# A change to a kernel

A Trainium2 kernel in Tile for eight cores. Each change is traced through the code before it is run; then its result is given, and at the end why.

## The inputs

From the reference program:

~~~python
kernel_name = 'mk_xattn_ffn_d1_seqx_r8_f24907'
~~~

The reference program's inputs, by name, type and shape, before any split over the cores:

~~~text
x: bfloat16 [32, 64, 128]
ctx_1024: bfloat16 [32, 64, 128]
L0_xattn_W_Q: bfloat16 [16, 128, 8]
L0_xattn_W_K: bfloat16 [16, 128, 8]
L0_xattn_W_V: bfloat16 [16, 128, 8]
L0_xattn_g_w: bfloat16 [128, 128]
L0_xattn_g_b: bfloat16 [128]
L0_xattn_out_w: bfloat16 [128, 128]
L0_xattn_out_b: bfloat16 [128]
L0_ffn_Wg: bfloat16 [128, 8]
L0_ffn_bg: bfloat16 [8]
L0_ffn_W1: bfloat16 [8, 128, 512]
L0_ffn_b1: bfloat16 [8, 512]
L0_ffn_W2: bfloat16 [8, 512, 128]
L0_ffn_b2: bfloat16 [8, 128]
~~~

## The kernel

This version passes the check below.

~~~python
import numpy as np
import ml_dtypes
import concourse.bass as bass
from concourse import mybir
F32 = mybir.dt.float32
F32R = mybir.dt.float32r
BF16 = mybir.dt.bfloat16
F16 = mybir.dt.float16
ALU = mybir.AluOpType
ACT = mybir.ActivationFunctionType
AX = mybir.AxisListType
ET = mybir.EngineType
SIM_SCALE = 32.0
GN_EPS = 1e-5 * SIM_SCALE * SIM_SCALE
LN_EPS = 1e-5
RANKS = [list(range(8))]
def input_shard_spec():
    axes = ("core_a", "core_b", "hbm")
    return {"x": (axes, None, None), "ctx_1024": (axes, None, None)}
def _tables():
    L, D, H = 64, 8, 16
    base = (np.arange(0, D, 2) + 0.4 * D) / (1.4 * D)
    power = (np.arange(-(L // 2), L - L // 2) / 512.0)[:, None]
    scale = base[None, :] ** power
    inv_freq = 1.0 / 10000.0 ** (np.arange(D // 2) / (D // 2))
    ang = np.arange(L)[:, None] * inv_freq[None, :]
    sin, cos = np.sin(ang), np.cos(ang)
    gam = 1.0 - np.exp(np.linspace(np.log(1.0 / 32.0), np.log(1.0 / 512.0), H))
    n = np.arange(L)
    decay = gam[:, None] ** (n[None, :] - 32)
    sign = np.tile([-1.0, 1.0], D // 2)[:, None]
    def expand(tab, dec, sgn=1.0):
        t = np.repeat(tab, 2, axis=-1).T * sgn
        return (t[None] * dec[:, None, :]).reshape(H * D, L)
    cq = expand(cos * scale, decay) * SIM_SCALE
    sq = expand(sin * scale, decay, sign) * SIM_SCALE
    ck = expand(cos / scale, 1.0 / decay)
    sk = expand(sin / scale, 1.0 / decay, sign)
    p = np.arange(128)
    mask4 = ((p[:, None] // 8) % 4 == np.arange(4)[None, :])
    f32 = np.concatenate([ck, sk, cq, sq, mask4], axis=1).astype(np.float32)
    causal = (n[None, :] >= (p % 64)[:, None]).astype(np.float64)
    blk = (p[:, None] // 8 == p[None, :] // 8) / 8.0
    cen = np.eye(128) - 1.0 / 128
    bf = lambda a: np.ascontiguousarray(a.astype(ml_dtypes.bfloat16)).view(np.float32)
    hf = lambda a: np.ascontiguousarray(a.astype(np.float16)).view(np.float32)
    late = np.concatenate([hf(causal), bf(blk), bf(cen)], axis=1)
    return f32, late
def kernel(tc, ins, outs):
    nc = tc.nc
    out = outs[0]
    tab_np, late_np = _tables()
    tab_d = nc.inline_tensor(tab_np, name="tabs")
    late_d = nc.inline_tensor(late_np, name="late")
    with (
        tc.sbuf_pool(name="const", bufs=1) as cp,
        tc.sbuf_pool(name="hbuf", bufs=8) as hp,
        tc.psum_pool(name="big", bufs=4) as big,
        tc.psum_pool(name="med", bufs=2) as med,
        tc.psum_pool(name="xps", bufs=1) as xps,
        tc.psum_pool(name="dps", bufs=1) as dps,
        tc.manual_schedule(engines={ET.PE, ET.DVE, ET.Activation, ET.Pool, ET.SP}),
    ):
        def sb(shape, dt, name):
            return cp.tile(shape, dt, name=name)
        x_sb = sb([128, 2, 128], BF16, "x_sb")
        c_sb = sb([128, 2, 128], BF16, "c_sb")
        w48 = sb([80, 128, 8], BF16, "w48")
        vx = sb([128, 16, 64], F16, "vx")
        id_b = sb([128, 128], BF16, "id_b")
        id_h = sb([128, 128], F16, "id_h")
        one_b = sb([128, 128], BF16, "one_b")
        tabs = sb([128, tab_np.shape[1]], F32, "tabs_s")
        late = sb([128, late_np.shape[1]], F32, "late_s")
        gow = sb([128, 2, 128], BF16, "gow")
        rows = sb([1, 128], BF16, "rows")
        bgb = sb([128, 8], BF16, "bgb")
        gb2 = sb([128, 2], F32, "gb2")
        colb = sb([128, 2], BF16, "colb")
        wg = sb([128, 8], BF16, "wg")
        w1r = sb([8, 512], BF16, "w1r")
        neg_d = nc.dram_tensor("neg_row", [8, 512], BF16)
        b2 = sb([128, 128], BF16, "b2")
        mwp = [sb([128, 128], F16, f"mwp{t}") for t in range(2)]
        w1 = sb([128, 8, 512], BF16, "w1")
        w2 = sb([128, 8, 4, 128], BF16, "w2")
        wz = sb([128, 128], BF16, "wz")
        nc.vector.memset(wz[:], 0.0)
        nc.vector.memset(vx[:], 0.0)
        nc.vector.memset(b2[:], 0.0)
        for t in range(2):
            nc.vector.memset(mwp[t][:], 0.0)
        x_d = ins["x"].rearrange("(t b) n d -> (b n) t d", t=2)
        c_d = ins["ctx_1024"].rearrange("(t b) n d -> (b n) t d", t=2)
        w1_d = ins["L0_ffn_W1"].rearrange("e d h -> d e h")
        w2_d = ins["L0_ffn_W2"].rearrange("e (p c) d -> p e c d", c=4)
        nc.sync.dma_start(out=x_sb[:], in_=x_d)
        nc.scalar.dma_start(out=c_sb[:], in_=c_d)
        nc.gpsimd.dma_start(out=w48[32:48], in_=ins["L0_xattn_W_Q"][:])
        nc.sync.dma_start(out=w48[0:16], in_=ins["L0_xattn_W_K"][:])
        nc.scalar.dma_start(out=w48[64:80], in_=ins["L0_xattn_W_V"][:])
        nc.scalar.preload_act_table_set("natural_log_exp_and_others")
        nc.sync.dma_start(out=tabs[:], in_=tab_d[:])
        nc.sync.dma_start(out=w1r[:], in_=ins["L0_ffn_W1"][:, 127, :])
        nc.sync.dma_start(out=gow[:, 0, :], in_=ins["L0_xattn_g_w"][:])
        nc.sync.dma_start(out=late[:], in_=late_d[:])
        nc.sync.dma_start(out=gow[:, 1, :], in_=ins["L0_xattn_out_w"][:])
        nc.gpsimd.memset(one_b[:], 1.0)
        for ident in (id_b, id_h):
            nc.gpsimd.affine_select(
                out=ident[:], in_=one_b[:], compare_op=ALU.is_equal, fill=0.0, base=0,
                pattern=[[-1, 128]], channel_multiplier=1,
            )
        causal = late[:, 0:32].bitcast(F16)
        cen = late[:, 96:160].bitcast(BF16)
        epst = sb([128, 2], F32, "epst")
        nc.gpsimd.memset(epst[:, 0:1], GN_EPS)
        nc.gpsimd.memset(epst[:, 1:2], LN_EPS)
        nhalf = sb([128, 1], F32, "nhalf")
        nc.gpsimd.memset(nhalf[:], -0.5)
        ones = sb([1, 128], BF16, "ones")
        nc.gpsimd.memset(ones[:], 1.0)
        avg_f = sb([128, 128], BF16, "avg_f")
        nc.gpsimd.memset(avg_f[:], 1.0 / 128)
        nc.gpsimd.dma_start(out=colb[:, 0:1], in_=ins["L0_xattn_g_b"][:].unsqueeze(1))
        nc.gpsimd.dma_start(out=colb[:, 1:2], in_=ins["L0_xattn_out_b"][:].unsqueeze(1))
        nc.gpsimd.dma_start(out=rows[:], in_=ins["L0_xattn_out_b"][:].unsqueeze(0))
        nc.gpsimd.tensor_copy(gb2[:, 0:1], colb[:, 0:1])
        nc.gpsimd.tensor_scalar(gb2[:, 1:2], colb[:, 0:1], -1.0, None, ALU.mult)
        xx = xps.tile([128, 256], F32, name="xx")
        dz = [None]
        def warm(k, n=128):
            for _ in range(k):
                nc.tensor.matmul(dz[0][:, 0:n], wz[:], wz[:, 0:n], start=True, stop=True)
        dz[0] = big.tile([128, 512], F32, name="dz", tag="z")
        warm(20)
        mv1 = sb([128, 2, 2], F32, "mv1")
        st1 = sb([128, 2, 6], F32, "st1")
        for t in range(2):
            nc.vector.bn_stats(st1[:, t], x_sb[:, t, :])
        for t in range(2):
            nc.vector.bn_aggr(mv1[:, t], st1[:, t])
        xn2T = sb([128, 2, 128], BF16, "xn2T")
        nc.gpsimd.memset(xn2T[96:128], 1.0)
        nc.sync.dma_start(out=w1[0:127, 0:4], in_=w1_d[0:127, 0:4])
        def negate():
            nc.vector.tensor_scalar(w1r[:], w1r[:], -1.0, None, ALU.mult)
            nc.sync.dma_start(out=neg_d[:], in_=w1r[:])
            nc.sync.dma_start(out=w1[0:127, 4:8], in_=w1_d[0:127, 4:8])
            nc.sync.dma_start(out=w1[127:128], in_=ins["L0_ffn_b1"][:].unsqueeze(0))
            nc.sync.dma_start(out=w2[:, 0:4], in_=w2_d[:, 0:4])
            nc.sync.dma_start(out=wg[:], in_=ins["L0_ffn_Wg"][:])
            nc.sync.dma_start(out=b2[0:8], in_=ins["L0_ffn_b2"][:])
            nc.sync.dma_start(out=bgb[:], in_=ins["L0_ffn_bg"][:].unsqueeze(0).to_broadcast([128, 8]))
        def fold(q):
            nc.gpsimd.dma_start(
                out=w1[0:127, 4 * q : 4 * q + 4],
                in_=neg_d[4 * q : 4 * q + 4].unsqueeze(0).to_broadcast([127, 4, 512]),
                accum_op=ALU.add,
            )
            if q == 1:
                nc.gpsimd.memset(w2[0:1, 4, 0, 0:2], 0.0)
                nc.sync.dma_start(out=w2[:, 4:8], in_=w2_d[:, 4:8])
        r1 = sb([128, 2], F32, "r1")
        nc.scalar.activation(r1[:], mv1[:, :, 1], ACT.Ln, bias=epst[:, 1:2])
        nc.scalar.activation(r1[:], r1[:], ACT.Exp, scale=-0.5)
        wT = {}
        def w_evac(ps, name):
            w = sb([128, 16, 8], BF16, f"w_{name}")
            r = sb([128, 16, 4, 2], BF16, f"wr_{name}")
            v = ps[:].rearrange("p e m -> p m e")
            vr = v.rearrange("p m (i two) -> p m i two", two=2)
            nc.scalar.copy(w[:], v)
            wT[name] = (w, r)
            for two in range(2):
                nc.scalar.copy(r[:, :, :, two], vr[:, :, :, 1 - two])
        def wsl(i):
            return w48[32 * i : 32 * i + 16], id_b[32 * i : 32 * i + 16, 32 * i : 32 * i + 16]
        wk_ps = big.tile([128, 8, 16], BF16, name="wk_ps", tag="z")
        wq_ps = big.tile([128, 8, 16], BF16, name="wq_ps", tag="z")
        wv_ps = big.tile([128, 9, 16], F32, name="wv_ps", tag="z")
        ctwo_ps = big.tile([128, 2, 128], BF16, name="ctwo_ps", tag="z")
        (wk_in, idk), (wq_in, idq), (wv_in, idv) = wsl(0), wsl(1), wsl(2)
        for t in range(2):
            nc.tensor.transpose(ctwo_ps[:, t, :], c_sb[:, t, :], id_b[:])
        for e in range(8):
            nc.tensor.transpose(wk_ps[:, e, :], wk_in[:, :, e], idk)
            nc.tensor.transpose(wq_ps[:, e, :], wq_in[:, :, e], idq)
        for e in range(8):
            nc.tensor.matmul(wv_ps[:, e, :], wv_in[:, :, e], idv, start=True, stop=True)
        cT = sb([128, 4, 2, 64], BF16, "cT")
        xn = sb([128, 2, 128], F16, "xn")
        nc.vector.tensor_copy(cT[:, :, 0, :], ctwo_ps[:].rearrange("p t (b n) -> p (t b) n", b=2))
        for t in range(2):
            nc.vector.tensor_scalar(
                xn[:, t], x_sb[:, t, :], mv1[:, t, 0:1], r1[:, t : t + 1], ALU.subtract, ALU.mult
            )
        w_evac(wk_ps, "k")
        w_evac(wq_ps, "q")
        xc = sb([128, 128], F32R, "xc")
        id_r = sb([128, 128], F32R, "id_r")
        id_f = sb([128, 128], F32, "id_f")
        kps = [med.tile([128, 256], F32, name="kps0", tag="m"), None]
        nc.tensor.matmul(kps[0][:], wT["k"][0][:], cT[:, :, 0, :], start=True, stop=True)
        xnT = sb([128, 2, 128], F16, "xnT")
        xp = med.tile([128, 2, 128], F16, name="xt_ps", tag="m")
        for t in range(2):
            nc.tensor.transpose(xp[:, t, :], xn[:, t], id_h[:])
        nc.scalar.copy(xnT[:], xp[:])
        kps[1] = big.tile([128, 256], F32, name="kps1", tag="z")
        nc.tensor.matmul(kps[1][:], wT["k"][1][:], cT[:, :, 0, :], start=True, stop=True)
        qps = [
            med.tile([128, 256], F32, name="qps0", tag="m"),
            dps.tile([128, 256], F32, name="qps1", tag="d"),
        ]
        for i in range(2):
            nc.tensor.matmul(qps[i][:], wT["q"][i][:], xnT[:], start=True, stop=True)
        for e in range(8):
            nc.tensor.matmul(wv_ps[:, 8, :], wv_in[:, :, e], idv, start=e == 0, stop=e == 7)
        gow_ps = med.tile([128, 3, 128], F32, name="gow_ps", tag="m")
        vps = med.tile([128, 4, 128], F32, name="vps", tag="m")
        nc.tensor.matmul(gow_ps[:, 0, :], gow[:, 0, :], id_b[:], start=True, stop=True)
        wgo = sb([128, 2, 128], BF16, "wgo")
        woc = sb([128, 128], F16, "woc")
        wv = sb([128, 16, 8], F16, "wv")
        wvf = sb([128, 8, 16], F32, "wvf")
        wvm = sb([128, 16], F32, "wvm")
        def wv_centre():
            nc.scalar.copy(wvf[:], wv_ps[:, 0:8, :])
            nc.scalar.mul(wvm[:], wv_ps[:, 8, :], -0.125)
            nc.gpsimd.tensor_tensor(
                wv[:], wvf[:].rearrange("p e m -> p m e"), wvm[:].unsqueeze(2).to_broadcast([128, 16, 8]), ALU.add
            )
        def tab(i):
            return tabs[:, 64 * i : 64 * i + 64].unsqueeze(1).to_broadcast([128, 2, 64])
        ka = [sb([128, 2, 64], F32, f"ka{t}") for t in range(2)]
        kb = [sb([128, 2, 64], F32, f"kb{t}") for t in range(2)]
        kk = [sb([128, 2, 64], F16, f"kk{t}") for t in range(2)]
        kexp = sb([128, 4, 4, 64], F16, "kexp")
        q_ab = [sb([128, 4, 64], F16, f"q_{i}") for i in range(2)]
        kv_ = [p[:].rearrange("p (b n) -> p b n", b=4) for p in kps]
        qv_ = [p[:].rearrange("p (b n) -> p b n", b=4) for p in qps]
        def kmul(i, t):
            nc.vector.tensor_tensor((ka, kb)[i][t][:], kv_[i][:, 2 * t : 2 * t + 2], tab(i), ALU.mult)
        def kadd(t):
            nc.vector.tensor_tensor(kk[t][:], ka[t][:], kb[t][:], ALU.add)
        def qmul(i, t):
            nc.vector.tensor_tensor(
                q_ab[i][:, 2 * t : 2 * t + 2], qv_[i][:, 2 * t : 2 * t + 2], tab(2 + i), ALU.mult
            )
        def kex(t, hh, eng):
            dst = kexp[:, 2 * t : 2 * t + 2, hh, :]
            m = tabs[:, 256 + hh : 257 + hh]
            if eng is nc.scalar:
                nc.scalar.mul(dst, kk[t][:], m)
            else:
                eng.tensor_scalar(dst, kk[t][:], m, None, ALU.mult)
        negate()
        kmul(0, 0)
        kmul(0, 1)
        kmul(1, 0)
        kadd(0)
        kmul(1, 1)
        kex(0, 3, nc.gpsimd)
        nc.gpsimd.tensor_copy(cT[:, :, 1, :], cT[:, :, 0, :])
        qmul(0, 0)
        qmul(1, 0)
        kex(0, 0, nc.vector)
        kadd(1)
        qmul(0, 1)
        qmul(1, 1)
        kex(1, 0, nc.vector)
        kex(1, 3, nc.vector)
        kex(0, 1, nc.scalar)
        kex(0, 2, nc.scalar)
        wv_centre()
        kex(1, 1, nc.scalar)
        nc.scalar.copy(wgo[:, 0, :], gow_ps[:, 0, :])
        kex(1, 2, nc.scalar)
        gps = dps.tile([128, 256], F32, name="gps", tag="d")
        sig = sb([128, 256], F32, "sig")
        gate = sb([128, 256], F32, "gate")
        def mkgate(t):
            ts = slice(128 * t, 128 * t + 128)
            nc.vector.scalar_tensor_tensor(gate[:, ts], gps[:, ts], gb2[:, 0:1], sig[:, ts], ALU.add, ALU.mult)
        vxv = vx[:].rearrange("p bg (a c) -> p bg a c", c=16)
        vpv = vps[:].rearrange("p b (g pp hh e) -> p (b g) pp hh e", g=4, pp=2, hh=2)
        def vproj():
            for b in range(4):
                nc.tensor.matmul(vps[:, b, :], cT[:, b], wv[:], start=True, stop=True)
        def vxp(hh):
            ps = slice(64 * hh, 64 * hh + 64)
            nc.scalar.copy(vxv[ps, :, 0::3, 8 * hh : 8 * hh + 8], vpv[ps, :, :, hh, :])
        wg32 = sb([128, 8], F32, "wg32")
        blk = late[:, 32:96].bitcast(BF16)
        avg = avg_f
        sims = [sb([128, 4, 2, 2, 64], F16, f"sims{t}") for t in range(2)]
        simr = [sb([128, 4, 64], F16, "simr")]
        def sim(t):
            order = (3, 0, 1, 2)
            sps = {g: big.tile([128, 2, 2, 64], F32, name="sp", tag="z") for g in order}
            steps = [(b, pp, i) for b in range(2) for pp in range(2) for i in range(2)]
            lag = 4
            for k in range(8 + lag):
                for g in order:
                    j = k - lag * (g == order[3])
                    if not 0 <= j < 8:
                        continue
                    b, pp, i = steps[j]
                    rs = slice(32 * g, 32 * g + 32)
                    nc.tensor.matmul(
                        sps[g][:, b, pp, :], kexp[rs, 2 * t + b, 2 * pp : 2 * pp + 2, :],
                        q_ab[i][rs, 2 * t + b], start=i == 0, stop=i == 1,
                    )
            cz = causal.unsqueeze(1).to_broadcast([128, 4, 64])
            for g in order:
                spv = sps[g][:].rearrange("p b q n -> p (b q) n")
                dst = sims[t][:, g].rearrange("p b q n -> p (b q) n")
                if g == 3 and t == 0:
                    nc.scalar.copy(simr[t][:], spv)
                    nc.gpsimd.tensor_tensor(dst, simr[t][:], cz, ALU.mult)
                else:
                    if t == 1 and g == order[3]:
                        mkgate(0)
                    nc.vector.tensor_tensor(dst, spv, cz, ALU.mult)
        rts = [None, None]
        def ret(t):
            rt = med.tile([128, 2, 64], F32, name="rt", tag="m")
            for b in range(2):
                for pp in range(2):
                    for g in range(4):
                        nc.tensor.matmul(
                            rt[32 * g : 32 * g + 32, b, :],
                            vx[:, 8 * t + 4 * b + g, 32 * pp : 32 * pp + 32],
                            sims[t][:, g, b, pp, :],
                            start=pp == 0, stop=pp == 1,
                        )
            rts[t] = rt[:].rearrange("p b n -> p (b n)")
        fold(0)
        sim(0)
        nc.tensor.matmul(gps[:], wgo[:, 0, :], xnT[:], start=True, stop=True)
        nc.scalar.activation(sig[:], gps[:], ACT.Exp, scale=-1.0, bias=gb2[:, 1:2])
        vproj()
        vxp(0)
        vxp(1)
        nc.scalar.activation(sig[:], sig[:], ACT.Ln, bias=1.0)
        nc.gpsimd.tensor_scalar(xc[:], x_sb[:, 0, :], mv1[:, 0, 0:1], None, ALU.subtract)
        nc.gpsimd.tensor_copy(id_r[:], id_h[:])
        fold(1)
        nc.gpsimd.tensor_copy(id_f[:], id_h[:])
        nc.gpsimd.tensor_copy(wg32[:], wg[:])
        nc.scalar.activation(sig[:], sig[:], ACT.Exp, scale=-1.0)
        sim(1)
        dz[0] = big.tile([128, 512], F32, name="dz", tag="z")
        sq = [sb([128, 128], BF16, f"sq{t}") for t in range(3)]
        rg = [sb([128, 128], F32, f"rg{t}") for t in range(2)]
        lv = [sb([128, 128], F32, f"lv{t}") for t in range(3)]
        gg = [sb([128, 128], F16, f"gg{t}") for t in range(2)]
        vp = [None, None, None]
        x1T = [None]
        def gn_b(t):
            vp[t] = (big, big, dps)[t].tile([128, 128], F32, name="vp", tag="zzd"[t])
            nc.tensor.matmul(vp[t][:], blk if t < 2 else avg[:], sq[t][:], start=True, stop=True)
        def gn_c(t):
            b = epst[:, 0:1] if t < 2 else epst[:, 1:2]
            nc.scalar.activation(lv[t][:], vp[t][:], ACT.Ln, bias=b)
            nc.scalar.activation(lv[t][:], lv[t][:], ACT.Exp, scale=-0.5)
        def gn_d(t):
            nc.vector.tensor_tensor(gg[t][:], rg[t][:], lv[t][:], ALU.mult)
        def oproj(t):
            nc.tensor.matmul(
                xx[:, 128 * t : 128 * t + 128], gg[t][:], wgo[:, 1, :],
                start=False, stop=False, skip_group_check=True,
            )
        ret(0)
        nc.scalar.activation(sq[0][:], rts[0], ACT.Square)
        nc.tensor.matmul(gow_ps[:, 1, :], gow[:, 1, :], id_b[:], start=True, stop=True)
        nc.tensor.matmul(gow_ps[:, 2, :], gow[:, 1, :], cen, start=True, stop=True)
        nc.scalar.copy(wgo[:, 1, :], gow_ps[:, 1, :])
        nc.scalar.copy(woc[:], gow_ps[:, 2, :])
        nc.tensor.matmul(
            xx[:].rearrange("p (t d) -> p t d", t=2), id_b[:], x_sb[:],
            start=True, stop=False, skip_group_check=True,
        )
        nc.vector.tensor_tensor(rg[0][:], rts[0], gate[:, 0:128], ALU.mult)
        gn_b(0)
        nc.tensor.matmul(
            xx[:].rearrange("p (t d) -> p t d", t=2), ones[:],
            rows[:].unsqueeze(1).to_broadcast([1, 2, 128]), start=False, stop=False, skip_group_check=True,
        )
        gn_c(0)
        gn_d(0)
        x1T[0] = big.tile([128, 128], F32, name="x1T", tag="z")
        nc.tensor.matmul(x1T[0][:], cen, colb[:, 1:2].to_broadcast([128, 128]), start=True, stop=False)
        nc.tensor.matmul(x1T[0][:], xc[:], id_r[:], start=False, stop=False)
        ret(1)
        nc.scalar.activation(sq[1][:], rts[1], ACT.Square)
        mkgate(1)
        nc.vector.tensor_tensor(rg[1][:], rts[1], gate[:, 128:256], ALU.mult)
        vp[1] = big.tile([128, 128], F32, name="vp", tag="z")
        nc.tensor.matmul(x1T[0][:], woc[:], gg[0][:], start=False, stop=True)
        oproj(0)
        nc.tensor.matmul(vp[1][:], blk, sq[1][:], start=True, stop=True)
        nc.scalar.activation(sq[2][:], x1T[0][:], ACT.Square)
        nc.scalar.activation(lv[1][:], vp[1][:], ACT.Ln, bias=epst[:, 0:1])
        warm(3)
        gn_b(2)
        nc.scalar.activation(lv[2][:], vp[2][:], ACT.Ln, bias=epst[:, 1:2])
        nc.scalar.activation(lv[1][:], lv[1][:], ACT.Exp, scale=-0.5)
        nc.scalar.activation(lv[2][:], lv[2][:], ACT.Exp, scale=-0.5)
        nc.scalar.preload_act_table_set("silu_and_others")
        xn2Tf = sb([128, 2, 128], F32, "xn2Tf")
        mws = [sb([128, 8], F32, f"mw{t}") for t in range(2)]
        accs = [sb([128, 128], F32, f"acc{t}") for t in range(2)]
        mv2 = sb([128, 2], F32, "mv2")
        st2 = sb([128, 6], F32, "st2")
        r2 = sb([128, 1], F32, "r2")
        x2 = sb([128, 128], F32, "x2")
        ls = [None, None]
        def logits_mm(t):
            ls[t] = otile([128, 8], "lg")
            nc.tensor.matmul(ls[t][:], xn2Tf[:, t, :], wg32[:], start=True, stop=True)
        ohs = [sb([128, 8], F32, f"oh{t}") for t in range(2)]
        rws = [sb([128, 1], F32, f"rw{t}") for t in range(2)]
        def router(t):
            l1 = sb([128, 8], F32, f"l1{t}")
            l2 = sb([128, 8], F32, f"l2{t}")
            th = sb([128, 8], F32, f"th{t}")
            mx = sb([128, 1], F32, f"mx{t}")
            den = sb([128, 8], F32, f"den{t}")
            ex = sb([128, 8], F32, f"ex{t}")
            nc.vector.tensor_tensor(l1[:], ls[t][:], bgb[:], ALU.add)
            nc.vector.reduce_max(mx[:], l1[:], axis=AX.X)
            nc.vector.tensor_scalar(ohs[t][:], l1[:], mx[:], None, ALU.is_equal)
            nc.vector.tensor_scalar(l2[:], l1[:], mx[:], None, ALU.subtract)
            yield
            nc.scalar.activation(th[:], l2[:], ACT.Tanh, scale=0.5)
            yield
            nc.vector.tensor_scalar(den[:], th[:], -1.0, 1.0, ALU.mult, ALU.add)
            yield
            nc.vector.reciprocal(den[:], den[:])
            yield
            nc.vector.scalar_tensor_tensor(ex[:], th[:], 1.0, den[:], ALU.add, ALU.mult, accum_out=rws[t][:])
            yield
            nc.vector.reciprocal(rws[t][:], rws[t][:])
            yield
            if t == 0:
                nc.vector.tensor_scalar(mwp[t][:, 0:8], ohs[t][:], rws[t][:], None, ALU.mult)
            else:
                nc.vector.tensor_scalar(mws[t][:], ohs[t][:], rws[t][:], None, ALU.mult)
                nc.gpsimd.tensor_copy(mwp[t][:, 0:8], mws[t][:])
            yield
        nd = [0]
        def otile(shape, name, dt=F32):
            nd[0] += 1
            if nd[0] % 3 == 0:
                return dps.tile(shape, dt, name=name, tag="d")
            return med.tile(shape, dt, name=name, tag="m")
        mwTs = [None, None]
        def bias2a(t):
            mt = otile([128, 128], "mt_ps", F16)
            nc.tensor.transpose(mt[:], mwp[t][:], id_h[:])
            mwTs[t] = sb([128, 128], F16, f"mwT{t}")
            nc.vector.tensor_copy(mwTs[t][:], mt[:])
        def bias2b(t):
            nc.tensor.matmul(
                xx[:, 128 * t : 128 * t + 128], mwTs[t][:], b2[:],
                start=False, stop=True, skip_group_check=True,
            )
        def addx(t, o):
            nc.vector.scalar_tensor_tensor(
                (accs if t else ys)[t][:], accs[t][:], rws[t][:], o, ALU.mult, ALU.add
            )
        ys = [sb([128, 128], BF16, f"y{t}") for t in range(2)]
        zs, hs = {}, {}
        def up(t, e):
            zs[t, e] = big.tile([128, 4, 128], F32, name="z", tag="z")
            for c in range(4):
                nc.tensor.matmul(zs[t, e][:, c, :], w1[:, e, c::4], xn2T[:, t, :], start=True, stop=True)
            h = hp.tile([128, 4, 128], BF16, name="h")
            nc.scalar.activation(h[:], zs[t, e][:], ACT.Silu)
            hs[t, e] = h
        def down(t, e):
            o = otile([128, 128], "o")
            for c in range(4):
                nc.tensor.matmul(o[:], hs[t, e][:, c, :], w2[:, e, c, :], start=c == 0, stop=c == 3)
            mw = (mws if (t, e) >= (1, 3) else ohs)[t][:, e : e + 1]
            if e == 0:
                nc.vector.tensor_scalar(accs[t][:], o[:], mw, None, ALU.mult)
            else:
                dst = ys[t] if (t, e) == (1, 7) else accs[t]
                nc.vector.scalar_tensor_tensor(dst[:], o[:], mw, accs[t][:], ALU.mult, ALU.add)
        every = sb([128, 2, 8, 128], BF16, "every")
        def send(t):
            with tc.collective(replica_groups=RANKS, shared_outs=[every[:, t]], sems=1) as cc:
                (recv,) = cc.sems
                inc = cc.remote_dma_broadcast_einops(
                    every[:, t], ys[t][:], remote_sem=recv, repeat="R p f -> S p R f"
                )
                cc.wait_inc(recv, inc, acquire=[every[:, t]])
            o_d = out.rearrange("(r t b) n d -> t (b n) r d", t=2, b=2)
            nc.sync.dma_start(out=o_d[t], in_=every[:, t])
        warm(9)
        nc.vector.tensor_tensor(xn2T[0:127, 0, :], x1T[0][0:127], lv[2][0:127], ALU.mult)
        nc.vector.tensor_tensor(xn2Tf[:, 0, :], x1T[0][:], lv[2][:], ALU.mult)
        gn_d(1)
        up(0, 0)
        up(0, 1)
        logits_mm(0)
        oproj(1)
        x1b = xx[:, 128:256]
        r0 = router(0)
        r1_ = router(1)
        nc.vector.bn_stats(st2[:], x1b)
        nc.vector.bn_aggr(mv2[:], st2[:])
        nc.vector.tensor_scalar(r2[:], mv2[:, 1:2], LN_EPS, None, ALU.add)
        nc.gpsimd.tensor_tensor(r2[:], r2[:], nhalf[:], ALU.pow)
        next(r0)
        up(0, 2)
        down(0, 0)
        nc.vector.tensor_scalar(x2[:], x1b, mv2[:, 0:1], r2[:], ALU.subtract, ALU.mult)
        up(0, 3)
        next(r0)
        down(0, 1)
        next(r0)
        up(0, 4)
        down(0, 2)
        xp2 = otile([128, 128], "xt2_ps")
        nc.tensor.transpose(xp2[:], x2[:], id_f[:])
        next(r0)
        nc.vector.tensor_copy(xn2Tf[:, 1, :], xp2[:])
        nc.vector.tensor_copy(xn2T[0:127, 1, :], xp2[0:127])
        up(0, 5)
        down(0, 3)
        next(r0)
        logits_mm(1)
        up(0, 6)
        down(0, 4)
        next(r0)
        next(r1_)
        up(0, 7)
        next(r1_)
        down(0, 5)
        next(r0)
        next(r1_)
        up(1, 0)
        down(0, 6)
        next(r1_)
        up(1, 1)
        bias2a(0)
        down(0, 7)
        next(r1_)
        up(1, 2)
        bias2b(0)
        down(1, 0)
        addx(0, xx[:, 0:128])
        send(0)
        next(r1_)
        up(1, 3)
        next(r1_)
        down(1, 1)
        up(1, 4)
        bias2a(1)
        down(1, 2)
        up(1, 5)
        bias2b(1)
        addx(1, xx[:, 128:256])
        down(1, 3)
        up(1, 6)
        down(1, 4)
        up(1, 7)
        down(1, 5)
        down(1, 6)
        down(1, 7)
        send(1)
~~~

## The check

Each version is built for the chip and then run in the instruction-level simulator with its race detector on. The run must end, and the outputs must be finite and agree with the reference within bounds. A version can fail by a data race, a semaphore race, a deadlock, NaN or inf, wrong values, a read of memory that it has not written, or a refusal by the build. The simulator fills memory that was never written with NaN and refuses most reads of bytes that still belong to an earlier tile. Tile gives a tile its slot at its first write; tiles of one tag take their slots in the order in which the code first writes them, while other ready work may be reordered; a deadlock over slots is found when the kernel is built.

## Change 1, to the kernel above

~~~diff
--- before.py
+++ after.py
@@ -358,6 +358,8 @@
         gg = [sb([128, 128], F16, f"gg{t}") for t in range(2)]
         vp = [None, None, None]
         x1T = [None]
+        def pairs(ap):
+            return ap.rearrange("p (b n two) -> p two b n", b=2, two=2)
         def gn_b(t):
             vp[t] = (big, big, dps)[t].tile([128, 128], F32, name="vp", tag="zzd"[t])
             nc.tensor.matmul(vp[t][:], blk if t < 2 else avg[:], sq[t][:], start=True, stop=True)
@@ -369,7 +371,7 @@
             nc.vector.tensor_tensor(gg[t][:], rg[t][:], lv[t][:], ALU.mult)
         def oproj(t):
             nc.tensor.matmul(
-                xx[:, 128 * t : 128 * t + 128], gg[t][:], wgo[:, 1, :],
+                xx[:, 128 * t : 128 * t + 128], pairs(gg[t][:]), wgo[:, 1, :],
                 start=False, stop=False, skip_group_check=True,
             )
         ret(0)
@@ -379,7 +381,7 @@
         nc.scalar.copy(wgo[:, 1, :], gow_ps[:, 1, :])
         nc.scalar.copy(woc[:], gow_ps[:, 2, :])
         nc.tensor.matmul(
-            xx[:].rearrange("p (t d) -> p t d", t=2), id_b[:], x_sb[:],
+            xx[:].rearrange("p (t d) -> p t d", t=2), pairs(id_b[:]), x_sb[:],
             start=True, stop=False, skip_group_check=True,
         )
         nc.vector.tensor_tensor(rg[0][:], rts[0], gate[:, 0:128], ALU.mult)
@@ -392,13 +394,13 @@
         gn_d(0)
         x1T[0] = big.tile([128, 128], F32, name="x1T", tag="z")
         nc.tensor.matmul(x1T[0][:], cen, colb[:, 1:2].to_broadcast([128, 128]), start=True, stop=False)
-        nc.tensor.matmul(x1T[0][:], xc[:], id_r[:], start=False, stop=False)
+        nc.tensor.matmul(x1T[0][:], xc[:], pairs(id_r[:]), start=False, stop=False)
         ret(1)
         nc.scalar.activation(sq[1][:], rts[1], ACT.Square)
         mkgate(1)
         nc.vector.tensor_tensor(rg[1][:], rts[1], gate[:, 128:256], ALU.mult)
         vp[1] = big.tile([128, 128], F32, name="vp", tag="z")
-        nc.tensor.matmul(x1T[0][:], woc[:], gg[0][:], start=False, stop=True)
+        nc.tensor.matmul(x1T[0][:], woc[:], pairs(gg[0][:]), start=False, stop=True)
         oproj(0)
         nc.tensor.matmul(vp[1][:], blk, sq[1][:], start=True, stop=True)
         nc.scalar.activation(sq[2][:], x1T[0][:], ACT.Square)
@@ -490,16 +492,18 @@
             else:
                 dst = ys[t] if (t, e) == (1, 7) else accs[t]
                 nc.vector.scalar_tensor_tensor(dst[:], o[:], mw, accs[t][:], ALU.mult, ALU.add)
-        every = sb([128, 2, 8, 128], BF16, "every")
+        every = sb([64, 2, 8, 2, 128], BF16, "every")
         def send(t):
             with tc.collective(replica_groups=RANKS, shared_outs=[every[:, t]], sems=1) as cc:
                 (recv,) = cc.sems
-                inc = cc.remote_dma_broadcast_einops(
-                    every[:, t], ys[t][:], remote_sem=recv, repeat="R p f -> S p R f"
-                )
+                inc = 0
+                for i in range(2):
+                    inc += cc.remote_dma_broadcast_einops(
+                        every[:, t, :, i], ys[t][64 * i : 64 * i + 64], remote_sem=recv, repeat="R p f -> S p R f"
+                    )
                 cc.wait_inc(recv, inc, acquire=[every[:, t]])
-            o_d = out.rearrange("(r t b) n d -> t (b n) r d", t=2, b=2)
-            nc.sync.dma_start(out=o_d[t], in_=every[:, t])
+            o_d = out.rearrange("(r t b) (n two) d -> t (b n) r (two d)", t=2, b=2, two=2)
+            nc.sync.dma_start(out=o_d[t], in_=every[:, t].rearrange("p r two d -> p r (two d)"))
         warm(9)
         nc.vector.tensor_tensor(xn2T[0:127, 0, :], x1T[0][0:127], lv[2][0:127], ALU.mult)
         nc.vector.tensor_tensor(xn2Tf[:, 0, :], x1T[0][:], lv[2][:], ALU.mult)
~~~

### Trace

**Step 1. The hunks in order.**
- New helper `pairs(ap)`: splits a 128-wide free axis as (b=2, n=32, two=2) and reorders it to (two, b, n).
- `oproj(t)`: stationary operand becomes `pairs(gg[t][:])`. It writes `xx` columns 128t to 128t+127.
- First matmul into `xx`: stationary operand becomes `pairs(id_b[:])`.
- `x1T[0]`: moving operand `id_r` becomes `pairs(id_r[:])`, an F32R operand.
- `x1T[0]`, last matmul: moving operand becomes `pairs(gg[0][:])`.
- `every`: from [128, 2, 8, 128] to [64, 2, 8, 2, 128] BF16.
- `send(t)`: two broadcasts on one `recv`, summed `inc`, a new output view and a new final DMA.

**Step 2. What permutation does `pairs` make?** Source column is 64b + 2n + two; result column is j = 64·two + 32b + n. j=0 is column 0, j=1 is column 2, j=31 is column 62. j=32 is column 64, j=63 is column 126. j=64 is column 1, j=127 is column 127. It is a bijection over 128. Steps are 1 (two), 64 (b) and 2 (n, 32 times), all along the free axis; dim 0 is still the partition. The Trainium skill's SBUF page states that partitions come from dim 0 alone, and that holds here.

**Step 3. Do the tokens match that split?** `x_d` uses "(t b) n d -> (b n) t d", so partition is 64b + token with token 0..63. The helper's b=2 and 64 = 32·2 fit. Position j holds batch b, token 2n+two.

**Step 4. Is every contribution to `xx` permuted alike?** `xx` takes four kinds of term.
- `pairs(id_b[:])` stationary: row j = `x_sb[perm(j)]`, for both t.
- `ones` with `rows`: the same in each row, so order does not matter.
- `oproj(0)` and `oproj(1)`: row j = the projection of token perm(j).
- `bias2b(t)`: stationary `mwTs[t]`, the transpose of `mwp[t]`; its order is whatever the router's order is, which step 5 settles.

Accumulation flags are unaltered: one `start=True` covering all 256 columns (1024 bytes, one bank), the rest `start=False`. The number of output partitions stays 128.

**Step 5. Does the router agree for both tiles?** For t=0, `x1T[0]` gets `cen` times a column broadcast (equal in all columns), `xc` with `pairs(id_r[:])` and `woc` with `pairs(gg[0][:])`. Column j is token perm(j) in each. `sq[2]`, `vp[2]` and `lv[2]` are computed per column from it, then `xn2T[0:127, 0, :]` and `xn2Tf[:, 0, :]`, all in j order. `logits_mm(0)`, `ohs[0]`, `rws[0]`, `mwp[0]`, `up(0, e)` and `down(0, e)` inherit it. For t=1 the path begins at `x1b = xx[:, 128:256]`, which is already in j order, and goes through `x2` and `xp2`. No unpermuted copy of `x_sb`, `gg` or `rg` enters after that point. So `addx` adds matching rows, and `ys[t]` is in j order.

**Step 6. Are the new matmul operands legal?** Could the strided stationary operand be refused? The kernel already uses `w1[:, e, c::4]` as stationary with step 4, and `wT["k"][0][:]` as a multi-dim stationary operand. Three free dims plus the partition make four, the size of the 4-D operand layout. In addition, 64b + 2n is 2(32b + n), so b and n are mergeable. Starts are at element 0, aligned. A moving shape that differs from the output shape is not new in kind: `kps[0][:]` is [128, 256] against `cT[:, :, 0, :]` at [128, 4, 64]. For `pairs(id_r[:])` the step is 8 bytes on an F32R moving operand; the Trainium skill does not say that this dtype needs unit step. A residual risk stays with the builder here.

**Step 7. Names and producers.** `pairs` is defined ahead of `oproj` and of all direct calls. `gg[0]` is written by `gn_d(0)` before both its readers, `id_r` by the Pool copy earlier, `id_b` by `affine_select`. The reads cover the same 256 or 512 bytes per partition as before.

**Step 8. Space for `every`.** Per partition 2·8·2·128·2 = 8192 bytes, formerly 4096. Growth is 4 KiB. The largest tiles, `w1` and `w2` at 8 KiB each and eight `h` slots at 1 KiB each, leave the pools far under the roughly 208 KiB usable.

**Step 9. The broadcasts, run by hand.** For t=0, i=0: destination `every[:, 0, :, 0]` is [64, 8, 128] with rank step 256 elements; source `ys[0][0:64]` is [64, 128]. "R p f -> S p R f" still finds p=64, R=8, f=128. i=1: source partitions 64..127 go to partitions 0..63, offset 128 elements. A DMA is not tied to lanes, so that move is possible. The two destinations interleave in 128-element runs without overlap. For t=1 the base moves by 4096 bytes, disjoint from t=0. Together they cover all 64·8·2·128 elements, so the final read meets no unwritten byte.

**Step 10. Can the wait pass early?** Two transfers per sender share `recv`. The Trainium skill's DMA page warns that only the full count of in-flight DMAs sharing a semaphore shows all data landed. The wait uses the sum from both calls, `cc.wait_inc(recv, inc, acquire=[every[:, t]])`, with no partial wait between them. Thus neither half can stand in for the other. Each `send` opens its own collective and semaphore. The internals of the collective helper are not printed; both calls fall inside the `with` whose `shared_outs` is all of `every[:, t]`.

**Step 11. The output view.** In "(r t b) (n two) d -> t (b n) r (two d)", n has stride 256 and b stride 8192 = 32·256, so (b n) merges to 64; (two d) is contiguous, 256. `o_d[t]` is [64, 8, 256]. The source "p r two d -> p r (two d)" is also [64, 8, 256], contiguous within r. Partition 32b+n, slot i holds row 64i+32b+n of `ys`, which is token 2n+i of batch b; the destination is row 2n+two with two=i. Last trip: p=63, i=1 is `ys` row 127, batch 1, token 63. Correct.

**Step 12. Forecast.** No fault follows from the printed lines. The riskiest new access is the pair of broadcasts into interleaved halves of `every`; the summed `inc` in the one `wait_inc` closes it. What remains is a builder rule on the strided F32R operand or on a broadcast between different partition ranges. The version is expected to pass.

Verdict before the run: it passes the check (chance of passing: 77 in 100).

### Result

The version was refused by the build.

~~~text
AssertionError: matmul: the stationary operand (lhsT) lowers to [[128, 128], [1, 2], [2, 64]], which must be a [K, M] pattern with exactly one free dimension (got 3 dims including the partition dim); slice or rearrange lhsT so its free dims merge (the compiler back end: "RHS AP can only have one free dimension")
~~~

## Trying a fix

The message rejects a stationary operand with two free dimensions after merging: [1, 2] and [2, 64]. `pairs` yields steps 1, 64 and 2 with counts 2, 2 and 32. The last two merge into 64 elements at step 2, but the jump back to column 1 cannot merge. The change sets this off at `pairs(id_b[:])`, the first such matmul traced; `pairs(gg[t][:])` in `oproj` has the same slip. The other two uses of `pairs` are moving operands. A repair must give each stationary operand one step while keeping the order. Each half, `i::2`, is 64 columns at step 2 and belongs in output partitions 64i to 64i+63. Two matmuls per product supply that, with no new tile and with the moving uses left as they are.

~~~diff
--- before.py
+++ after.py
@@ -371,8 +371,9 @@
             nc.vector.tensor_tensor(gg[t][:], rg[t][:], lv[t][:], ALU.mult)
         def oproj(t):
-            nc.tensor.matmul(
-                xx[:, 128 * t : 128 * t + 128], pairs(gg[t][:]), wgo[:, 1, :],
-                start=False, stop=False, skip_group_check=True,
-            )
+            for i in range(2):
+                nc.tensor.matmul(
+                    xx[64 * i : 64 * i + 64, 128 * t : 128 * t + 128], gg[t][:, i::2], wgo[:, 1, :],
+                    start=False, stop=False, skip_group_check=True,
+                )
         ret(0)
         nc.scalar.activation(sq[0][:], rts[0], ACT.Square)
@@ -381,8 +382,9 @@
         nc.scalar.copy(wgo[:, 1, :], gow_ps[:, 1, :])
         nc.scalar.copy(woc[:], gow_ps[:, 2, :])
-        nc.tensor.matmul(
-            xx[:].rearrange("p (t d) -> p t d", t=2), pairs(id_b[:]), x_sb[:],
-            start=True, stop=False, skip_group_check=True,
-        )
+        for i in range(2):
+            nc.tensor.matmul(
+                xx[64 * i : 64 * i + 64].rearrange("p (t d) -> p t d", t=2), id_b[:, i::2], x_sb[:],
+                start=True, stop=False, skip_group_check=True,
+            )
         nc.vector.tensor_tensor(rg[0][:], rts[0], gate[:, 0:128], ALU.mult)
         gn_b(0)
~~~

Each stationary operand now has one free dimension, 64 columns at step 2, as `w1[:, e, c::4]` has one at step 4. Row 64i+m receives column 2m+i, the order of `pairs`. The two starting matmuls clear different quadrants of the bank, so neither harms the other, and the later full-width terms find every bit set. Output slices by partition have a precedent in `ret`. The strided F32R moving operand and the half-partition broadcasts come later and remain the main risks. Chance of passing: 77 in 100.

The patched version passed the check.

The run confirms that `id_b[:, i::2]` and `gg[t][:, i::2]` are accepted as stationary operands, and that the strided F32R operand and the half-partition broadcasts pass the same check; the patched version was not run on a chip. The patch cures the fault for the check. It keeps the whole change and costs three additional matmuls, one for `id_b` and one in each call of `oproj`. The two hunks were tested together only.

## Why change 1 failed

The deciding rule comes from the message: after merging, the stationary operand of a matmul without a DoubleRow `perf_mode` must be the partition dimension plus exactly one free dimension. Before the change, `id_b[:]` and `gg[t][:]` were whole tiles, each one contiguous run of 128 columns, so both kept to it. Moving operands do not fall under this rule, and the patched version passes with `pairs(id_r[:])` and `pairs(gg[0][:])` unchanged.

On a chip. The build refuses this version, so no program exists and nothing reaches a chip.

The trace in hindsight. Step 6 went wrong: "Three free dims plus the partition make four, the size of the 4-D operand layout." It assumed that the general operand layout settles what a stationary operand may be, but the limit for `lhsT` is narrower. It merged b and n and then never tried the remaining pair, where one run would need an outer step of 2·64 = 128 and the step is 1.

Its precedents do not carry the case. `wT["k"][0][:]` is a whole contiguous tile, so 16 × 8 merges into one run of 128, and `w1[:, e, c::4]` has a single free step of 4. Every multi-dimensional stationary operand of the passing code merges in this way, `kexp[rs, 2 * t + b, 2 * pp : 2 * pp + 2, :]` and `cT[:, b]` included. That pattern was visible before the run.

Step 12 placed the remaining doubt on the strided F32R operand and on the broadcasts. The patched version keeps both and passes. The permutation traced in steps 2 to 5 recounts correctly.

To carry over. When a change puts a rearranged view into the stationary operand of a matmul without a DoubleRow `perf_mode`, write out its [step, count] pairs and merge them: more than one remaining free dimension is refused by the build. For a view that keeps more than one, a precedent counts only if its dimensions do not merge either.
